# A change to a kernel

A Trainium2 kernel in raw Bass. Each change is traced through the code before it is run; then its result is given, and at the end why.

## The inputs

From the reference program:

~~~python
kernel_name = 'mk_cond_resid_d1_seqx_r4_c2baba'
_drawn_inputs = setup_inputs
def setup_inputs(seed: int=0):
    np.random.seed(seed)
    _w = jnp.asarray
    def _rec_inputs():
        import jax
        import jax.numpy as jnp
        _rk = jax.random.key(seed)
        x = 7.22e-05 + 1 * jax.random.normal(jax.random.fold_in(_rk, 1), (2, 1024, 256), jnp.float32)
        _lenS = 1024 - jax.random.randint(jax.random.fold_in(_rk, 7), (2,), 0, max(1, 1024 // 4) + 1, jnp.int32)
        _lenS2 = 1024 - jax.random.randint(jax.random.fold_in(_rk, 8), (2,), 0, max(1, 1024 // 4) + 1, jnp.int32)
        cond_2048 = 0.997298 + 0.498944 * jax.random.normal(jax.random.fold_in(_rk, 11), (2, 512), jnp.float32)
        return (x, cond_2048)
    x, cond_2048 = _rec_inputs()
    def _L0_cond_setup():
        import jax, jax.numpy as jnp
        import numpy as np
        EPS_IN = 1e-05
        EPS_DM = 1e-08
        def _dcoef(weight, style):
            return jax.lax.rsqrt(jnp.einsum('oi,bi->bo', jnp.square(weight), jnp.square(style)) + EPS_DM)
        key = jax.random.key(seed)
        ks = jax.random.split(key, 7)
        B, S, H = (8, 256, 256)
        lim = 1.0 / np.sqrt(H)
        u = lambda k, shp: jax.random.uniform(k, shp, jnp.float32, -lim, lim)
        return {'x': jax.random.normal(ks[0], (B, S, H), jnp.float32), 'q_weight': u(ks[1], (H, H)), 'k_weight': u(ks[2], (H, H)), 'v_weight': u(ks[3], (H, H)), 'w_weight': u(ks[4], (H, H)), 'u_weight': u(ks[5], (H, H)), 'styles': jax.random.normal(ks[6], (B, 2 * H), jnp.float32) * 0.5 + 1.0, 'num_heads': 16}
    _L0_cond_all = _L0_cond_setup()
    _L0_cond_in = {k: v for k, v in _L0_cond_all.items() if k in ('q_weight', 'k_weight', 'v_weight', 'w_weight', 'u_weight')}
    del _L0_cond_all
    return {'x': x, 'cond_2048': cond_2048, 'L0_cond_q_weight': _L0_cond_in['q_weight'], 'L0_cond_k_weight': _L0_cond_in['k_weight'], 'L0_cond_v_weight': _L0_cond_in['v_weight'], 'L0_cond_w_weight': _L0_cond_in['w_weight'], 'L0_cond_u_weight': _L0_cond_in['u_weight']}
def setup_inputs(seed=0):
    import zlib
    import numpy as np
    out = dict(_drawn_inputs(seed))
    spreads = {}
    factors = {}
    for name, (base, spread) in spreads.items():
        noise = np.random.default_rng([zlib.crc32(name.encode()), seed]).standard_normal(out[name].shape)
        drawn = base * np.exp(spread * noise) if base else spread * noise
        out[name] = jnp.asarray(drawn.astype(out[name].dtype))
    for name, factor in factors.items():
        out[name] = (out[name] * factor).astype(out[name].dtype)
    return out
~~~

## The kernel

This version passes the check below. Parts that the changes do not touch are left out, as marked.

~~~python
from contextlib import ExitStack
import concourse.bass as bass
from concourse import mybir
F32 = mybir.dt.float32
BF16 = mybir.dt.bfloat16
ALU = mybir.AluOpType
ACT = mybir.ActivationFunctionType
AX = mybir.AxisListType
P = 128
NH = 16
Q, K, V, W, U = range(5)
Q_PIECES = (0, 1, 2, 0, 1, 0)
K_PIECES = (0, 0, 0, 1, 1, 2)
def cond_attention(nc: bass.Bass, x, cond, wq, wk, wv, ww, wu, out):
    B, S, H = x.shape
    D = H // NH
    HH = H // P
    TB = S // P
    NT = B * TB
    G = B * HH
    HG = NH // HH
    PG = HG // 2
    PAIRS = G * PG
    HEADS = 2 * PAIRS
    C = S // 512
    KR = len(Q_PIECES) * D
    ROWS = KR + 3
    VW = 2 * D
    STEPS = TB
    CH = TB * C
    EARLY = 3
    SCALE = float(D) ** -0.5
    x_v = x.rearrange("b (t p) h -> p (b t) h", p=P)
    out_v = out.rearrange("b (t p) h -> p (b t) h", p=P)
    w_in = (wq, wk, wv, ww, wu)
    piece_dram = [nc.dram_tensor(n, (G, HG, 3, D, S), BF16, kind="Internal").ap()
                  for n in ("q_pieces", "k_pieces")]
    den_dram = nc.dram_tensor("denominators", (HEADS, S), F32, kind="Internal").ap()
    rec_dram = nc.dram_tensor("reciprocals", (HEADS, S), F32, kind="Internal").ap()
    with ExitStack() as ctx:
        def sb(name, shape, dt):
            return ctx.enter_context(nc.sbuf_tensor(name, shape, dt))
        def sem(name):
            return ctx.enter_context(nc.semaphore(name))
        ps = ctx.enter_context(nc.psum_tensor("ps", [P, 8, 512], F32))
        MAX_BANKS, ST_BANK, PV_BANK = 3, 3, 7
        JOB_BANKS = 5
        X = sb("X", [P, NT, H], F32)
        xs = sb("xs", [P, NT, H], F32)
        xT = sb("xT", [P, HH, B * S], F32)
        Vall = sb("Vall", [P, G, TB, P], F32)
        prob = sb("prob", [P, 4, 2, S], F32)
        qst = sb("qst", [P, 4, 2, S], BF16)
        kst = sb("kst", [P, 4, 2, S], BF16)
        vbuf = sb("vbuf", [P, PG, TB, 2, VW], F32)
        ob = sb("ob", [P, 2, 512], F32)
        Wr = sb("Wr", [P, 5, HH, H], F32)
        Wsc = sb("Wsc", [P, 2, HH, H], F32)
        WT = sb("WT", [P, 3, HH, H], F32)
        WUT = sb("WUT", [P, 2, B, HH, H], F32)
        Mb = sb("Mb", [P, B, HH, H], F32)
        shared = sb("shared", [P, 7 * S], F32)
        AT = shared[:, 0:G * S].rearrange("p (g t) -> p g t", g=G)
        RD = shared[:, G * S:(G + 3) * S].rearrange("p (g t) -> p g t", g=3)
        full = shared[:, 0:2 * S].rearrange("p (i t) -> p i t", i=2)
        rest = shared[:, 2 * S:4 * S].rearrange("p (i t) -> p i t", i=2)
        pieces = shared[:, 4 * S:7 * S].bitcast(BF16).rearrange("p (i c t) -> p i c t", i=2, c=3)
# ... lines 68 to 70 left out
        dsum = sb("dsum", [P, 5, B, HH], F32)
        dcoef = sb("dcoef", [P, 5, B, HH], F32)
# ... lines 73 to 77 left out
        minus_half = sb("minus_half", [P, 5 * G], F32)
# ... lines 79 to 83 left out
        mpc = sb("mpc", [P, 2, 3, TB], BF16)
        mT = sb("mT", [3 * TB, 4, P], BF16)
        junk = shared[:, 2 * S:2 * S + H]
        den = xs[:, 4, 0:(G - 1) * S * HG // P]
        denl = xs[:, 5, 0:S * HG // P]
        yb = xs[:, 0:4]
        warm = sb("warm", [P, 1], F32)
        zeros = sb("zeros", [P, TB], F32)
        x_loaded = [sem(f"x_loaded{b}") for b in range(B)]
# ... lines 93 to 95 left out
        styled, squared = sem("styled"), sem("squared")
        dcoef_ready, vs2_ready = sem("dcoef_ready"), sem("vs2_ready")
# ... lines 98 to 100 left out
        split_rest, split_last = sem("split_rest"), sem("split_last")
        stored = [sem(f"stored{i}") for i in range(2)]
        stack_loaded = [sem(f"stack_loaded{i}") for i in range(4)]
# ... lines 104 to 106 left out
        mrow_loaded = [sem(f"mrow_loaded{i}") for i in range(4)]
        st_done, exp_done, pv_done = sem("st_done"), sem("exp_done"), sem("pv_done")
        v_ready, pv_free = sem("v_ready"), sem("pv_free")
        ob_moved = [sem(f"ob_moved{i}") for i in range(2)]
        ones_ready = sem("ones_ready")
        den_loaded, rec_ready, rec_stored, rd_loaded, at_ready = (
            sem("den_loaded"), sem("rec_ready"), sem("rec_stored"), sem("rd_loaded"), sem("at_ready"))
        y_done, y_added = sem("y_done"), sem("y_added")
        y_stored = [sem(f"y_stored{i}") for i in range(4)]
        jobs = [("wt", w) for w in (Q, K, V)]
        jobs += [("xt", t) for t in range(TB // 2)]
# ... lines 118 to 123 left out
        jobs += [("wu", i, b) for b in range(B) for i in range(2)]
        jobs += [("m", b) for b in range(B)]
        on_dve = [j[0] in ("wu", "m") for j in jobs]
        FIRST_CHUNK = 15
        def chunks_after(n):
            last = len(jobs) - 1
            if n < FIRST_CHUNK:
                return []
            at = 2 * (n - FIRST_CHUNK)
            upto = EARLY * CH + 4 if n == last else min(at + 2, EARLY * CH + 4)
            return [divmod(i, CH) for i in range(at, upto)]
        def emptied(eng, n):
            count = sum(d == on_dve[n] for d in on_dve[:n + 1])
            eng.wait_ge(job_dve if on_dve[n] else job_act, count)
        def qk_index(g, m):
            return 2 * g + m
        block = ctx.enter_context(nc.Block())
        @block.sync
        def _(sp):
            sp.dma_start(cb[:, 0], cond[0].rearrange("(s h) -> s h", s=2).partition_broadcast(P)).then_inc(cond_loaded, 16)
            sp.dma_start(cb[:, 1], cond[1].rearrange("(s h) -> s h", s=2).partition_broadcast(P)).then_inc(cond_loaded, 16)
            sp.dma_start(X[:, 0:TB], x_v[:, 0:TB]).then_inc(x_loaded[0], 16)
            for w in (V, W, U):
                sp.dma_start(Wr[:, w], w_in[w].rearrange("(a p) h -> p a h", p=P)).then_inc(w_loaded[w], 16)
            for b in range(B):
                with nc.allow_non_contiguous_dma(reason="one style for each partition"):
                    sp.dma_start(s2col[:, b], cond[b, H:2 * H].rearrange("(a p) -> p a", p=P)).then_inc(s2_loaded, 16)
            sp.dma_start(X[:, TB:NT], x_v[:, TB:NT]).then_inc(x_loaded[1], 16)
            def store_pieces(g, m):
                i = qk_index(g, m)
                sp.wait_ge(split_last, i + 1)
                for c in range(3):
                    sp.dma_start(piece_dram[m][g, :, c], pieces[:, i % 2, c]).then_inc(stored[i % 2], 16)
            def load_stacks(g, j):
                for m, stack in ((Q, qst), (K, kst)):
                    src = piece_dram[m][g, 2 * j:2 * j + 2].rearrange("h c d t -> (c d) h t")
                    if m == Q:
                        runs = ((0, 0, 3), (3, 0, 2), (5, 0, 1))
                    else:
                        runs = tuple((r, K_PIECES[r], 1) for r in range(6))
                    for row, piece, n in runs:
                        sp.dma_start(stack[row * D:(row + n) * D, j], src[piece * D:(piece + n) * D]).then_inc(stack_loaded[j], 16)
            def move_mrow(h, hg):
                sp.wait_ge(mrow_copied, h + 1)
                for c in range(3):
                    sp.dma_start(qst[KR + c:KR + c + 1, hg // 2, hg % 2].rearrange("o (a t) -> o a t", a=TB),
                                 mT[c * TB:(c + 1) * TB, hg % 4]).then_inc(mrow_loaded[hg // 2], 16)
            def move_output(g, j):
                sp.wait_ge(pv_free, g * PG + j + 2)
                for hd in range(2):
                    for c in range(C):
                        row = 32 * (2 * hd + c)
                        sp.dma_start(AT[(2 * j + hd) * D:(2 * j + hd + 1) * D, g, c * 512:(c + 1) * 512],
                                     ob[row:row + D, j % 2]).then_inc(ob_moved[j % 2], 16)
                sp.dma_start(den_dram[bass.ds(g * HG + 2 * j, 2)].rearrange("h (c t) -> (h c) t", c=C),
                             ob[D:P:32, j % 2]).then_inc(ob_moved[j % 2], 16)
            for g in range(G):
                for m in (Q, K):
                    store_pieces(g, m)
                if g == 0:
                    sp.wait_ge(stored[0], 48)
                    sp.wait_ge(stored[1], 48)
                    load_stacks(0, 0)
                    load_stacks(0, 1)
            move_mrow(0, 0)
            move_mrow(1, 1)
            for i in range(2):
                sp.wait_ge(stored[i], 48 * G)
            def pair(g, j, final):
                p = g * PG + j
                if not final or j < 2:
                    sp.wait_ge(st_done, 2 * STEPS * p + 1)
                    load_stacks(g + (j + 2) // PG, (j + 2) % PG)
                if not final or j < 3:
                    move_mrow(2 * p + 2, (2 * j + 2) % HG)
                    move_mrow(2 * p + 3, (2 * j + 3) % HG)
                move_output(g, j)
            with sp.Fori(0, G - 1) as g:
                for j in range(PG):
                    pair(g, j, False)
            def reciprocals(g0, n, tile, k):
                rows = slice(g0 * HG, (g0 + n) * HG)
                flat = den_dram[rows].rearrange("h t -> (h t)").rearrange("(p f) -> p f", p=P)
                back = rec_dram[rows].rearrange("h t -> (h t)").rearrange("(p f) -> p f", p=P)
                sp.dma_start(tile, flat).then_inc(den_loaded, 16)
                sp.wait_ge(rec_ready, k + 1)
                sp.dma_start(back, tile).then_inc(rec_stored, 16)
                sp.wait_ge(rec_stored, 16 * (k + 1))
                for i in range(n):
                    g = g0 + i
                    for h in range(HG):
                        sp.dma_start(RD[h * D:(h + 1) * D, i],
                                     rec_dram[g * HG + h].partition_broadcast(D)).then_inc(rd_loaded, 16)
            for i in range(2):
                sp.wait_ge(ob_moved[i], 16 * 5 * 2 * (G - 1))
            pair(G - 1, 0, True)
            pair(G - 1, 1, True)
            reciprocals(0, G - 1, den, 0)
            pair(G - 1, 2, True)
            pair(G - 1, 3, True)
            for i in range(2):
                sp.wait_ge(ob_moved[i], 16 * 5 * 2 * G)
            sp.wait_ge(at_ready, G - 1)
            reciprocals(G - 1, 1, denl, 1)
        @block.gpsimd
        def _(pool):
            own = 0
# ... lines 231 to 242 left out
            def inverse_roots(b):
                t = slice(b * TB, (b + 1) * TB)
                pool.wait_ge(var_ready, b + 1)
                nc.gpsimd.tensor_scalar(vareps[:, t], mv[:, t, 1], 1e-5, None, ALU.add).then_inc(pool_own, 1)
                pool.wait_ge(pool_own, 4 + b)
                nc.gpsimd.tensor_tensor(rstd[:, t], vareps[:, t], minus_half[:, 0:TB], ALU.pow).then_inc(rstd_ready, 1)
            inverse_roots(0)
            flat = dsum[:].rearrange("p w b a -> p (w b a)")
            pool.wait_ge(squared, 5 * G)
            nc.gpsimd.tensor_scalar(flat, flat, 1e-8, None, ALU.add).then_inc(dcoef_ready, 1)
            pool.wait_ge(dcoef_ready, 1)
            nc.gpsimd.tensor_tensor(dcoef[:].rearrange("p w b a -> p (w b a)"), flat, minus_half[:], ALU.pow).then_inc(dcoef_ready, 1)
            pool.wait_ge(dcoef_ready, 2)
            pool.wait_ge(s2_loaded, 32)
            nc.gpsimd.tensor_tensor(vs2[:].rearrange("p b a -> p (b a)"), dcoef[:, V].rearrange("p b a -> p (b a)"),
                                    s2col[:].rearrange("p b a -> p (b a)"), ALU.mult).then_inc(vs2_ready, 1)
            def split_max(h, hb):
                pool.wait_ge(negmax_ready, h + 1)
                nc.gpsimd.tensor_tensor(mpc[:, hb, 0], nm[:, hb], zeros[:], ALU.add).then_inc(msplit_own, 1)
                pool.wait_ge(msplit_own, 4 * h + 1)
# ... lines 263 to 269 left out
            def values(g, j):
                nc.gpsimd.tensor_copy(vbuf[:, j, :, :, 0:D],
                                      Vall[:, g, :, 2 * j * D:2 * (j + 1) * D].rearrange("p t (h d) -> p t h d", h=2)
                                      ).then_inc(v_ready, 1)
            for n, job in enumerate(jobs):
                if job[0] == "xt" and job[1] == TB // 2:
                    inverse_roots(1)
                if job[0] == "qk" and job[3] == C - 1:
                    i = qk_index(job[1], job[2])
                    pool.wait_ge(split_rest, 2 * (i + 1))
                    nc.gpsimd.tensor_tensor(pieces[:, i % 2, 2], rest[:, i % 2], pieces[:, i % 2, 1],
                                            ALU.subtract).then_inc(split_last, 1)
                if job == ("v", TB // 2 - 1):
# ... lines 283 to 303 left out
        def _(dve):
            own = [0]
            def after(ins):
                own[0] += 1
                ins.then_inc(dve_own, 1)
                dve.wait_ge(dve_own, own[0])
            def norm_stats(b):
                t = slice(b * TB, (b + 1) * TB)
                dve.wait_ge(x_loaded[b], 16)
                after(nc.vector.tensor_tensor(xs[:, t], X[:, t], cb[:, b, 0:1].to_broadcast([P, TB, H]), ALU.mult))
                for i in range(b * TB, (b + 1) * TB):
                    last = nc.vector.bn_stats(stats[:, i], xs[:, i])
                after(last)
                for i in range(b * TB, (b + 1) * TB):
                    last = nc.vector.bn_aggr(mv[:, i], stats[:, i])
                last.then_inc(var_ready, 1)
            def norm_apply(b):
                dve.wait_ge(rstd_ready, b + 1)
                for i in range(b * TB, (b + 1) * TB):
                    nc.vector.tensor_scalar(xs[:, i], xs[:, i], mv[:, i, 0:1], rstd[:, i:i + 1],
                                            ALU.subtract, ALU.mult).then_inc(xhat_ready, 1)
            def style(n, w, b):
                dve.wait_ge(w_loaded[w], 16)
                if n >= 2:
                    dve.wait_ge(squared, HH * (n - 1))
                part = 0 if w in (Q, K, V) else 1
                nc.vector.tensor_tensor(wsty[:, n % 2], Wr[:, w], cb[:, b, part:part + 1].to_broadcast([P, HH, H]),
                                        ALU.mult).then_inc(styled, 1)
            dve.wait_ge(cond_loaded, 32)
            norm_stats(0)
            for n in range(4):
                style(n, n // B, n % B)
            norm_apply(0)
            for n in range(4, 5 * B):
                style(n, n // B, n % B)
            def reduce_chunk(h, i, hb):
                bank = (i if i < 6 else i + 1) % MAX_BANKS
                dve.wait_ge(chunk_done, h * CH + i + 1)
                nc.vector.tensor_reduce(mx[:, hb, i // C, i % C:i % C + 1], ps[:, bank], AX.X, ALU.max).then_inc(max_done, 1)
                if i == CH - 1:
                    dve.wait_ge(max_done, (h + 1) * CH)
                    nc.vector.tensor_reduce(nm[:, hb], mx[:, hb], AX.X, ALU.max, negate=True).then_inc(negmax_ready, 1)
            for n, job in enumerate(jobs):
                if job == ("xt", TB // 2):
                    norm_stats(1)
                    norm_apply(1)
                if job[0] == "qk" and job[3] == C - 1:
                    i = qk_index(job[1], job[2])
                    emptied(dve, n)
                    if i >= 2:
                        dve.wait_ge(split_last, i - 1)
                        dve.wait_ge(stored[i % 2], 48 * (i // 2))
                    nc.vector.tensor_tensor(rest[:, i % 2], full[:, i % 2], pieces[:, i % 2, 0],
                                            ALU.subtract).then_inc(split_rest, 1)
                    dve.wait_ge(split_rest, 2 * i + 1)
                    nc.vector.tensor_copy(pieces[:, i % 2, 1], rest[:, i % 2]).then_inc(split_rest, 1)
                if job[0] == "wu":
                    _, i, b = job
                    dve.wait_ge(job_done, n + 1)
# ... lines 363 to 386 left out
                for k in range(2):
                    for i in range(CH):
                        reduce_chunk(2 * r + (EARLY + 1 + k), i, k)
            def normalise(groups, tile, k):
                dve.wait_ge(den_loaded, 16 * (k + 1))
                nc.vector.reciprocal(tile, tile).then_inc(rec_ready, 1)
                dve.wait_ge(rd_loaded, 16 * HG * (groups[-1] + 1))
                for i, g in enumerate(groups):
                    nc.vector.tensor_tensor(AT[:, g], AT[:, g], RD[:, i], ALU.mult).then_inc(at_ready, 1)
            def add(t):
                dve.wait_ge(y_done, t + 1)
                if t >= 4:
                    dve.wait_ge(y_stored[t % 4], 16 * (t // 4))
                nc.vector.tensor_tensor(yb[:, t % 4], ps[:, t % 3, 0:H], X[:, t], ALU.add).then_inc(y_added, 1)
            normalise(range(G - 1), den, 0)
            for t in range(TB):
                add(t)
            normalise([G - 1], denl, 1)
            for t in range(TB, NT):
                add(t)
        @block.scalar
        def _(act):
            act.wait_ge(ident_ready, 1)
# ... lines 410 to 412 left out
            def squares(n, w, b):
                act.wait_ge(styled, n + 1)
                for a in range(HH):
                    if n or a:
                        act.wait_ge(squared, HH * n + a)
                    nc.scalar.activation(junk, wsty[:, n % 2, a], ACT.Square,
                                         accum_out=dsum[:, w, b, a:a + 1]).then_inc(squared, 1)
            def copy_mrow(h, hq):
                act.wait_ge(turned, h + 1)
                nc.scalar.copy(mT[:, hq], ps[0:3 * TB, 6 % MAX_BANKS].bitcast(BF16)[:, 0:P]).then_inc(mrow_copied, 1)
            for n, job in enumerate(jobs):
                if n in (3, 7):
                    for k in (range(4) if n == 3 else range(4, 5 * B)):
                        squares(k, k // B, k % B)
                bank = ST_BANK + n % JOB_BANKS
                if job[0] in ("wt", "xt", "qk", "v"):
                    act.wait_ge(job_done, n + 1)
# ... lines 430 to 434 left out
                if job[0] == "qk":
                    _, g, m, c = job
                    i = qk_index(g, m)
                    act.wait_ge(dcoef_ready, 2)
                    if i >= 2:
                        act.wait_ge(split_rest, 2 * (i - 1))
                        act.wait_ge(stored[i % 2], 48 * (i // 2))
                    col = slice(c * 512, (c + 1) * 512)
                    scale = dcoef[:, m, g // HH, g % HH:g % HH + 1]
                    nc.scalar.activation(full[:, i % 2, col], ps[:, bank], ACT.Copy, scale=scale)
# ... lines 445 to 449 left out
                        last = nc.scalar.copy(Vall[:, b * HH + a, t % TB:t % TB + 2],
                                              ps[:, bank].rearrange("p (t o) -> p t o", t=2)[:, :, a * P:(a + 1) * P])
                    last.then_inc(job_act, 1)
                for h, i in chunks_after(n):
                    if i == 5 and h:
                        copy_mrow(h - 1, (h - 1) % 4)
            def exps(n, s):
# ... lines 457 to 462 left out
            def pair(i, half, p, last_m):
                for s in range(1, STEPS):
                    exps(p * STEPS + s, s)
                    if s == 1 and (last_m is None or 2 * p + 2 <= last_m):
                        copy_mrow(2 * p + 2, (2 * half + 2) % 4)
                    if s == 5 and (last_m is None or 2 * p + 3 <= last_m):
                        copy_mrow(2 * p + 3, (2 * half + 3) % 4)
                if last_m is None or p < PAIRS - 1:
                    exps((p + 1) * STEPS, 0)
                act.wait_ge(pv_done, (p + 1) * STEPS)
                if last_m is None or p >= 2:
                    act.wait_ge(ob_moved[half], 80 * i)
                nc.scalar.copy(ob[:, half], ps[:, PV_BANK]).then_inc(pv_free, 1)
# ... lines 476 to 489 left out
        def _(pe):
# ... lines 491 to 504 left out
            def turn_max(h, hb, own_chunks):
                pe.wait_ge(negmax_split, h + 1)
                pe.wait_ge(max_done, own_chunks)
                nc.tensor.transpose(ps[0:3 * TB, 6 % MAX_BANKS].bitcast(BF16)[:, 0:P],
                                    mpc[:, hb].rearrange("p c t -> p (c t)"), identb[:]).then_inc(turned, 1)
            def chunk(h, i, slot, hd, first=False):
                form_chunk(h, i, slot, hd, first)
                if i == 5 and not first:
                    turn_max(h - 1, 1 - hd, h * CH + 4)
            def stack_ready(g, j):
                pe.wait_ge(stack_loaded[j], 16 * 9 * (g + 1))
            pe.wait_ge(ident_ready, 1)
            for n, job in enumerate(jobs):
                bank = ST_BANK + n % JOB_BANKS
# ... lines 519 to 569 left out
            def half_scores(n, s, slot, hd):
                if not isinstance(n, int) or n >= 1:
                    pe.wait_ge(exp_done, 2 * n + hd - 1)
                for c in range(C):
                    last = nc.tensor.matmul(ps[:, ST_BANK + 2 * hd + c], kst[0:ROWS, slot, hd, s * P:(s + 1) * P],
                                            qst[0:ROWS, slot, hd, c * 512:(c + 1) * 512], start=True, stop=True)
                last.then_inc(st_done, 1)
            def weigh_values(n, s, j):
                pe.wait_ge(exp_done, 2 * n + 2)
                for hd in range(2):
                    for c in range(C):
                        row = 32 * (2 * hd + c)
                        last = nc.tensor.matmul(ps[row:row + VW, PV_BANK], vbuf[:, j, s, hd],
                                                prob[:, s % 4, hd, c * 512:(c + 1) * 512],
                                                start=(s == 0), stop=(s == STEPS - 1), tile_position=(0, row))
                last.then_inc(pv_done, 1)
            def step(g, j, s, final):
# ... lines 587 to 590 left out
                if final and k >= HG:
                    head_chunks = []
                if s == 0:
                    pe.wait_ge(mrow_loaded[j], 96 * (g + 1))
                if s == 4 and head_chunks:
                    stack_ready(g + k // HG, (k % HG) // 2)
                half_scores(n, s, j, 0)
                for h, slot, hd, i in head_chunks[:2]:
                    chunk(h, i, slot, hd)
                half_scores(n, s, j, 1)
                for h, slot, hd, i in head_chunks[2:]:
                    chunk(h, i, slot, hd)
                if final and k == HG and s == 5:
                    turn_max(HEADS - 1, 1, HEADS * CH)
                if s == 1:
                    pe.wait_ge(v_ready, p + 1)
                    pe.wait_ge(pv_free, p + 1)
                if s >= 1:
                    weigh_values(n - 1, s - 1, j)
            def first_step(g, j, final):
                step(g, j, 0, final)
                weigh_values((g * PG + j) * STEPS - 1, STEPS - 1, (j - 1) % PG)
            for n in range(len(jobs) - JOB_BANKS, len(jobs)):
                emptied(pe, n)
            pe.wait_ge(ones_ready, 2)
            pe.wait_ge(mrow_loaded[0], 96)
            half_scores(0, 0, 0, 0)
            half_scores(0, 0, 0, 1)
            def group(g, final):
                for j in range(PG):
                    for s in range(1, STEPS):
                        step(g, j, s, final)
                    if j < PG - 1:
                        first_step(g, j + 1, final)
                    elif not final:
                        first_step(g + 1, 0, False)
                    else:
                        weigh_values(PAIRS * STEPS - 1, STEPS - 1, PG - 1)
            with pe.Fori(0, G - 1) as g:
                group(g, False)
            group(G - 1, True)
            def result(t):
                b = t // TB
                if t >= 3:
                    pe.wait_ge(y_added, t - 2)
                for a in range(HH):
                    nc.tensor.matmul(ps[:, t % 3, 0:H], xT[:, a, t * P:(t + 1) * P], Mb[:, b, a],
                                     start=(a == 0), stop=False)
                for a in range(HH):
                    last = nc.tensor.matmul(ps[:, t % 3, 0:H], AT[:, b * HH + a, (t % TB) * P:(t % TB + 1) * P],
                                            WUT[:, 0, b, a], start=False, stop=(a == HH - 1))
                last.then_inc(y_done, 1)
            pe.wait_ge(at_ready, G - 1)
            for t in range(TB):
                result(t)
            pe.wait_ge(at_ready, G)
            for t in range(TB, NT):
                result(t)
_INS = ["x", "cond_2048", "L0_cond_q_weight", "L0_cond_k_weight", "L0_cond_v_weight", "L0_cond_w_weight",
        "L0_cond_u_weight"]
_OUTS = [((2, 1024, 256), "float32")]
def kernel(**inputs):
# ... lines 653 to 658 left out
    for name in _INS:
        a = _np.ascontiguousarray(inputs[name])
        arrays[f"in_{name}_dram"] = a
        args.append(nc.dram_tensor(f"in_{name}_dram", a.shape, _mybir.dt.from_np(a.dtype), kind="ExternalInput").ap())
    for i, (shape, dtype) in enumerate(_OUTS):
        dt = _mybir.dt.from_np(_np.dtype(dtype))
        args.append(nc.dram_tensor(f"out_{i}_dram", shape, dt, kind="ExternalOutput").ap())
# ... lines 666 to 670 left out
~~~

## The check

Each version is built for the chip and then run in the instruction-level simulator with its race detector on. The run must end, and the outputs must be finite and agree with the reference within bounds. A version can fail by a data race, a semaphore race, a deadlock, NaN or inf, wrong values, a read of memory that it has not written, or a refusal by the build. The simulator fills memory that was never written with NaN and refuses most reads of bytes that still belong to an earlier tile. The race detector takes semaphore waits and drains, with what follows from them, as order. Queue order serves between TensorE's matmuls and transposes, except in the row-tile case below; on another engine it does not order a compute instruction's write after an earlier compute instruction's read, whatever the distance. It also counts as data races, when nothing orders them, two engines on one PSUM bank and 32-partition quadrant, reads included; two matmuls from different row tiles of one tiling mode into one bank and quadrant; and two Pool instructions in which different Q7 cores both read or both write the same 16 partitions, the cores being counted from each operand's start partition. A wait on an engine's compute instruction covers its earlier compute instructions. Most reads of SBUF or PSUM bytes last written under another tensor's name are refused, padding included.

## Change 1, to the kernel above

~~~diff
--- before.py
+++ after.py
@@ -29,11 +29,12 @@
     STEPS = TB
     CH = TB * C
     EARLY = 3
+    RUN = 16 * len(Q_PIECES)
     SCALE = float(D) ** -0.5
     x_v = x.rearrange("b (t p) h -> p (b t) h", p=P)
     out_v = out.rearrange("b (t p) h -> p (b t) h", p=P)
     w_in = (wq, wk, wv, ww, wu)
-    piece_dram = [nc.dram_tensor(n, (G, HG, 3, D, S), BF16, kind="Internal").ap()
+    piece_dram = [nc.dram_tensor(n, (G, HG, KR // D, D, S), BF16, kind="Internal").ap()
                   for n in ("q_pieces", "k_pieces")]
     den_dram = nc.dram_tensor("denominators", (HEADS, S), F32, kind="Internal").ap()
     rec_dram = nc.dram_tensor("reciprocals", (HEADS, S), F32, kind="Internal").ap()
@@ -84,8 +85,9 @@
         mpc = sb("mpc", [P, 2, 3, TB], BF16)
         mT = sb("mT", [3 * TB, 4, P], BF16)
         junk = shared[:, 2 * S:2 * S + H]
-        den = xs[:, 4, 0:(G - 1) * S * HG // P]
-        denl = xs[:, 5, 0:S * HG // P]
+        denf = xs[:, 4, 0:S * (HEADS - 4) // P]
+        denl = xs[:, 5, 0:S * 2 // P]
+        rlast = xs[:, 6:8].rearrange("p a h -> p (a h)")
         yb = xs[:, 0:4]
         warm = sb("warm", [P, 1], F32)
         zeros = sb("zeros", [P, TB], F32)
@@ -111,6 +113,7 @@
         ones_ready = sem("ones_ready")
         den_loaded, rec_ready, rec_stored, rd_loaded, at_ready = (
             sem("den_loaded"), sem("rec_ready"), sem("rec_stored"), sem("rd_loaded"), sem("at_ready"))
+        rd_last, split_second, dcoef_own = sem("rd_last"), sem("split_second"), sem("dcoef_own")
         y_done, y_added = sem("y_done"), sem("y_added")
         y_stored = [sem(f"y_stored{i}") for i in range(4)]
         jobs = [("wt", w) for w in (Q, K, V)]
@@ -124,50 +127,51 @@
         jobs += [("wu", i, b) for b in range(B) for i in range(2)]
         jobs += [("m", b) for b in range(B)]
         on_dve = [j[0] in ("wu", "m") for j in jobs]
-        FIRST_CHUNK = 15
+        FIRST_CHUNK = 21
         def chunks_after(n):
             last = len(jobs) - 1
             if n < FIRST_CHUNK:
                 return []
-            at = 2 * (n - FIRST_CHUNK)
-            upto = EARLY * CH + 4 if n == last else min(at + 2, EARLY * CH + 4)
-            return [divmod(i, CH) for i in range(at, upto)]
+            total, at = EARLY * CH + 4, 3 * (n - FIRST_CHUNK)
+            return [divmod(i, CH) for i in range(min(at, total), total if n == last else min(at + 3, total))]
         def emptied(eng, n):
             count = sum(d == on_dve[n] for d in on_dve[:n + 1])
             eng.wait_ge(job_dve if on_dve[n] else job_act, count)
         def qk_index(g, m):
             return 2 * g + m
+        LAST_BANKS = (3, 4, 5, 6, 7, 0, 1, 2)
         block = ctx.enter_context(nc.Block())
         @block.sync
         def _(sp):
             sp.dma_start(cb[:, 0], cond[0].rearrange("(s h) -> s h", s=2).partition_broadcast(P)).then_inc(cond_loaded, 16)
             sp.dma_start(cb[:, 1], cond[1].rearrange("(s h) -> s h", s=2).partition_broadcast(P)).then_inc(cond_loaded, 16)
-            sp.dma_start(X[:, 0:TB], x_v[:, 0:TB]).then_inc(x_loaded[0], 16)
+            for t in range(0, TB, TB // 2):
+                sp.dma_start(X[:, t:t + TB // 2], x_v[:, t:t + TB // 2]).then_inc(x_loaded[0], 16)
             for w in (V, W, U):
                 sp.dma_start(Wr[:, w], w_in[w].rearrange("(a p) h -> p a h", p=P)).then_inc(w_loaded[w], 16)
             for b in range(B):
                 with nc.allow_non_contiguous_dma(reason="one style for each partition"):
                     sp.dma_start(s2col[:, b], cond[b, H:2 * H].rearrange("(a p) -> p a", p=P)).then_inc(s2_loaded, 16)
-            sp.dma_start(X[:, TB:NT], x_v[:, TB:NT]).then_inc(x_loaded[1], 16)
+            for t in range(TB, NT, TB // 2):
+                sp.dma_start(X[:, t:t + TB // 2], x_v[:, t:t + TB // 2]).then_inc(x_loaded[1], 16)
             def store_pieces(g, m):
                 i = qk_index(g, m)
-                sp.wait_ge(split_last, i + 1)
-                for c in range(3):
-                    sp.dma_start(piece_dram[m][g, :, c], pieces[:, i % 2, c]).then_inc(stored[i % 2], 16)
+                for run, c in sorted(enumerate((Q_PIECES, K_PIECES)[m]), key=lambda rc: rc[1]):
+                    if c == 0:
+                        emptied(sp, jobs.index(("qk", g, m, C - 1)))
+                    elif c == 1:
+                        sp.wait_ge(split_second, i + 1)
+                    else:
+                        sp.wait_ge(split_last, i + 1)
+                    sp.dma_start(piece_dram[m][g, :, run], pieces[:, i % 2, c]).then_inc(stored[i % 2], 16)
             def load_stacks(g, j):
                 for m, stack in ((Q, qst), (K, kst)):
-                    src = piece_dram[m][g, 2 * j:2 * j + 2].rearrange("h c d t -> (c d) h t")
-                    if m == Q:
-                        runs = ((0, 0, 3), (3, 0, 2), (5, 0, 1))
-                    else:
-                        runs = tuple((r, K_PIECES[r], 1) for r in range(6))
-                    for row, piece, n in runs:
-                        sp.dma_start(stack[row * D:(row + n) * D, j], src[piece * D:(piece + n) * D]).then_inc(stack_loaded[j], 16)
+                    sp.dma_start(stack[0:KR, j], piece_dram[m][g, 2 * j:2 * j + 2].rearrange("h c d t -> (c d) h t")
+                                 ).then_inc(stack_loaded[j], 16)
             def move_mrow(h, hg):
                 sp.wait_ge(mrow_copied, h + 1)
-                for c in range(3):
-                    sp.dma_start(qst[KR + c:KR + c + 1, hg // 2, hg % 2].rearrange("o (a t) -> o a t", a=TB),
-                                 mT[c * TB:(c + 1) * TB, hg % 4]).then_inc(mrow_loaded[hg // 2], 16)
+                sp.dma_start(qst[KR:ROWS, hg // 2, hg % 2].rearrange("c (a t) -> c a t", a=TB),
+                             mT[:, hg % 4]).then_inc(mrow_loaded[hg // 2], 16)
             def move_output(g, j):
                 sp.wait_ge(pv_free, g * PG + j + 2)
                 for hd in range(2):
@@ -181,50 +185,63 @@
                 for m in (Q, K):
                     store_pieces(g, m)
                 if g == 0:
-                    sp.wait_ge(stored[0], 48)
-                    sp.wait_ge(stored[1], 48)
+                    sp.wait_ge(stored[0], RUN)
+                    sp.wait_ge(stored[1], RUN)
                     load_stacks(0, 0)
                     load_stacks(0, 1)
             move_mrow(0, 0)
             move_mrow(1, 1)
             for i in range(2):
-                sp.wait_ge(stored[i], 48 * G)
-            def pair(g, j, final):
+                sp.wait_ge(stored[i], RUN * G)
+            def rows(g, j):
                 p = g * PG + j
-                if not final or j < 2:
-                    sp.wait_ge(st_done, 2 * STEPS * p + 1)
-                    load_stacks(g + (j + 2) // PG, (j + 2) % PG)
-                if not final or j < 3:
-                    move_mrow(2 * p + 2, (2 * j + 2) % HG)
-                    move_mrow(2 * p + 3, (2 * j + 3) % HG)
+                move_mrow(2 * p + 2, (2 * j + 2) % HG)
+                move_mrow(2 * p + 3, (2 * j + 3) % HG)
+            def pair(g, j):
+                p = g * PG + j
+                rows(g, j)
+                sp.wait_ge(st_done, 2 * STEPS * (p + 1) + 1)
+                load_stacks(g + (j + 3) // PG, (j + 3) % PG)
                 move_output(g, j)
+            sp.wait_ge(st_done, 1)
+            load_stacks(0, 2)
             with sp.Fori(0, G - 1) as g:
                 for j in range(PG):
-                    pair(g, j, False)
-            def reciprocals(g0, n, tile, k):
-                rows = slice(g0 * HG, (g0 + n) * HG)
-                flat = den_dram[rows].rearrange("h t -> (h t)").rearrange("(p f) -> p f", p=P)
-                back = rec_dram[rows].rearrange("h t -> (h t)").rearrange("(p f) -> p f", p=P)
+                    pair(g, j)
+            def reciprocals(h0, n, tile, k):
+                flat = den_dram[h0:h0 + n].rearrange("h t -> (h t)").rearrange("(p f) -> p f", p=P)
+                back = rec_dram[h0:h0 + n].rearrange("h t -> (h t)").rearrange("(p f) -> p f", p=P)
                 sp.dma_start(tile, flat).then_inc(den_loaded, 16)
                 sp.wait_ge(rec_ready, k + 1)
                 sp.dma_start(back, tile).then_inc(rec_stored, 16)
                 sp.wait_ge(rec_stored, 16 * (k + 1))
-                for i in range(n):
-                    g = g0 + i
-                    for h in range(HG):
-                        sp.dma_start(RD[h * D:(h + 1) * D, i],
-                                     rec_dram[g * HG + h].partition_broadcast(D)).then_inc(rd_loaded, 16)
+            def spread(h, n, slot):
+                sp.dma_start(RD[h % HG * D:(h % HG + n) * D, slot],
+                             rec_dram[h:h + n].unsqueeze(1).to_broadcast([n, D, S])).then_inc(rd_loaded, 16)
+            rows(G - 1, 0)
+            sp.wait_ge(st_done, 2 * STEPS * ((G - 1) * PG + 1) + 1)
+            load_stacks(G - 1, 3)
+            move_output(G - 1, 0)
+            rows(G - 1, 1)
+            move_output(G - 1, 1)
             for i in range(2):
-                sp.wait_ge(ob_moved[i], 16 * 5 * 2 * (G - 1))
-            pair(G - 1, 0, True)
-            pair(G - 1, 1, True)
-            reciprocals(0, G - 1, den, 0)
-            pair(G - 1, 2, True)
-            pair(G - 1, 3, True)
-            for i in range(2):
-                sp.wait_ge(ob_moved[i], 16 * 5 * 2 * G)
-            sp.wait_ge(at_ready, G - 1)
-            reciprocals(G - 1, 1, denl, 1)
+                sp.wait_ge(ob_moved[i], 16 * 5 * (2 * G - 1))
+            rows(G - 1, 2)
+            reciprocals(0, HEADS - 4, denf, 0)
+            for g in range(G - 1):
+                spread(g * HG, HG, g)
+            move_output(G - 1, 2)
+            sp.wait_ge(ob_moved[0], 16 * 5 * 2 * G)
+            reciprocals(HEADS - 4, 2, denl, 1)
+            sp.wait_ge(at_ready, 1)
+            spread((G - 1) * HG, 6, 0)
+            move_output(G - 1, 3)
+            sp.wait_ge(rec_ready, 3)
+            for hd in range(2):
+                for c in range(C):
+                    row = 32 * (2 * hd + c) + D
+                    sp.dma_start(RD[(6 + hd) * D:(7 + hd) * D, 0, c * 512:(c + 1) * 512],
+                                 rlast[row:row + D]).then_inc(rd_last, 16)
         @block.gpsimd
         def _(pool):
             own = 0
@@ -246,16 +263,21 @@
                 nc.gpsimd.tensor_scalar(vareps[:, t], mv[:, t, 1], 1e-5, None, ALU.add).then_inc(pool_own, 1)
                 pool.wait_ge(pool_own, 4 + b)
                 nc.gpsimd.tensor_tensor(rstd[:, t], vareps[:, t], minus_half[:, 0:TB], ALU.pow).then_inc(rstd_ready, 1)
+            def demodulate(w0, n, k):
+                at = slice(w0, w0 + n)
+                sums, roots = (a[:, at].rearrange("p w b a -> p (w b a)") for a in (dsum, dcoef))
+                pool.wait_ge(squared, G * (w0 + n))
+                nc.gpsimd.tensor_scalar(sums, sums, 1e-8, None, ALU.add).then_inc(dcoef_own, 1)
+                pool.wait_ge(dcoef_own, k + 1)
+                nc.gpsimd.tensor_tensor(roots, sums, minus_half[:, 0:G * n], ALU.pow).then_inc(dcoef_ready, 1)
+            demodulate(Q, 2, 0)
             inverse_roots(0)
-            flat = dsum[:].rearrange("p w b a -> p (w b a)")
-            pool.wait_ge(squared, 5 * G)
-            nc.gpsimd.tensor_scalar(flat, flat, 1e-8, None, ALU.add).then_inc(dcoef_ready, 1)
-            pool.wait_ge(dcoef_ready, 1)
-            nc.gpsimd.tensor_tensor(dcoef[:].rearrange("p w b a -> p (w b a)"), flat, minus_half[:], ALU.pow).then_inc(dcoef_ready, 1)
+            demodulate(V, 3, 1)
             pool.wait_ge(dcoef_ready, 2)
             pool.wait_ge(s2_loaded, 32)
             nc.gpsimd.tensor_tensor(vs2[:].rearrange("p b a -> p (b a)"), dcoef[:, V].rearrange("p b a -> p (b a)"),
                                     s2col[:].rearrange("p b a -> p (b a)"), ALU.mult).then_inc(vs2_ready, 1)
+            inverse_roots(1)
             def split_max(h, hb):
                 pool.wait_ge(negmax_ready, h + 1)
                 nc.gpsimd.tensor_tensor(mpc[:, hb, 0], nm[:, hb], zeros[:], ALU.add).then_inc(msplit_own, 1)
@@ -272,11 +294,9 @@
                                       Vall[:, g, :, 2 * j * D:2 * (j + 1) * D].rearrange("p t (h d) -> p t h d", h=2)
                                       ).then_inc(v_ready, 1)
             for n, job in enumerate(jobs):
-                if job[0] == "xt" and job[1] == TB // 2:
-                    inverse_roots(1)
                 if job[0] == "qk" and job[3] == C - 1:
                     i = qk_index(job[1], job[2])
-                    pool.wait_ge(split_rest, 2 * (i + 1))
+                    pool.wait_ge(split_second, i + 1)
                     nc.gpsimd.tensor_tensor(pieces[:, i % 2, 2], rest[:, i % 2], pieces[:, i % 2, 1],
                                             ALU.subtract).then_inc(split_last, 1)
                 if job == ("v", TB // 2 - 1):
@@ -309,7 +329,7 @@
                 dve.wait_ge(dve_own, own[0])
             def norm_stats(b):
                 t = slice(b * TB, (b + 1) * TB)
-                dve.wait_ge(x_loaded[b], 16)
+                dve.wait_ge(x_loaded[b], 32)
                 after(nc.vector.tensor_tensor(xs[:, t], X[:, t], cb[:, b, 0:1].to_broadcast([P, TB, H]), ALU.mult))
                 for i in range(b * TB, (b + 1) * TB):
                     last = nc.vector.bn_stats(stats[:, i], xs[:, i])
@@ -330,12 +350,16 @@
                 nc.vector.tensor_tensor(wsty[:, n % 2], Wr[:, w], cb[:, b, part:part + 1].to_broadcast([P, HH, H]),
                                         ALU.mult).then_inc(styled, 1)
             dve.wait_ge(cond_loaded, 32)
+            for n in range(2 * B):
+                style(n, n // B, n % B)
             norm_stats(0)
-            for n in range(4):
+            for n in range(2 * B, 4 * B):
                 style(n, n // B, n % B)
             norm_apply(0)
-            for n in range(4, 5 * B):
+            for n in range(4 * B, 5 * B):
                 style(n, n // B, n % B)
+            norm_stats(1)
+            norm_apply(1)
             def reduce_chunk(h, i, hb):
                 bank = (i if i < 6 else i + 1) % MAX_BANKS
                 dve.wait_ge(chunk_done, h * CH + i + 1)
@@ -344,19 +368,13 @@
                     dve.wait_ge(max_done, (h + 1) * CH)
                     nc.vector.tensor_reduce(nm[:, hb], mx[:, hb], AX.X, ALU.max, negate=True).then_inc(negmax_ready, 1)
             for n, job in enumerate(jobs):
-                if job == ("xt", TB // 2):
-                    norm_stats(1)
-                    norm_apply(1)
                 if job[0] == "qk" and job[3] == C - 1:
                     i = qk_index(job[1], job[2])
                     emptied(dve, n)
                     if i >= 2:
                         dve.wait_ge(split_last, i - 1)
-                        dve.wait_ge(stored[i % 2], 48 * (i // 2))
                     nc.vector.tensor_tensor(rest[:, i % 2], full[:, i % 2], pieces[:, i % 2, 0],
                                             ALU.subtract).then_inc(split_rest, 1)
-                    dve.wait_ge(split_rest, 2 * i + 1)
-                    nc.vector.tensor_copy(pieces[:, i % 2, 1], rest[:, i % 2]).then_inc(split_rest, 1)
                 if job[0] == "wu":
                     _, i, b = job
                     dve.wait_ge(job_done, n + 1)
@@ -387,23 +405,29 @@
                 for k in range(2):
                     for i in range(CH):
                         reduce_chunk(2 * r + (EARLY + 1 + k), i, k)
-            def normalise(groups, tile, k):
-                dve.wait_ge(den_loaded, 16 * (k + 1))
-                nc.vector.reciprocal(tile, tile).then_inc(rec_ready, 1)
-                dve.wait_ge(rd_loaded, 16 * HG * (groups[-1] + 1))
-                for i, g in enumerate(groups):
-                    nc.vector.tensor_tensor(AT[:, g], AT[:, g], RD[:, i], ALU.mult).then_inc(at_ready, 1)
-            def add(t):
+            def add(t, bank):
                 dve.wait_ge(y_done, t + 1)
                 if t >= 4:
                     dve.wait_ge(y_stored[t % 4], 16 * (t // 4))
-                nc.vector.tensor_tensor(yb[:, t % 4], ps[:, t % 3, 0:H], X[:, t], ALU.add).then_inc(y_added, 1)
-            normalise(range(G - 1), den, 0)
+                nc.vector.tensor_tensor(yb[:, t % 4], ps[:, bank, 0:H], X[:, t], ALU.add).then_inc(y_added, 1)
+            dve.wait_ge(den_loaded, 16)
+            nc.vector.reciprocal(denf, denf).then_inc(rec_ready, 1)
+            for g in range(G - 1):
+                dve.wait_ge(rd_loaded, 16 * (G - 1))
+                nc.vector.tensor_tensor(AT[:, g], AT[:, g], RD[:, g], ALU.mult).then_inc(at_ready, 1)
+            dve.wait_ge(den_loaded, 32)
+            nc.vector.reciprocal(denl, denl).then_inc(rec_ready, 1)
+            dve.wait_ge(pv_free, PAIRS + 1)
+            nc.vector.reciprocal(rlast, ob[:, (PAIRS - 1) % 2]).then_inc(rec_ready, 1)
             for t in range(TB):
-                add(t)
-            normalise([G - 1], denl, 1)
+                add(t, t % 3)
+            dve.wait_ge(rd_loaded, 16 * G)
+            dve.wait_ge(rd_last, 64)
+            for i in range(2):
+                dve.wait_ge(ob_moved[i], 80 * 2 * G)
+            nc.vector.tensor_tensor(AT[:, G - 1], AT[:, G - 1], RD[:, 0], ALU.mult).then_inc(at_ready, 1)
             for t in range(TB, NT):
-                add(t)
+                add(t, LAST_BANKS[t - TB])
         @block.scalar
         def _(act):
             act.wait_ge(ident_ready, 1)
@@ -421,8 +445,8 @@
                 act.wait_ge(turned, h + 1)
                 nc.scalar.copy(mT[:, hq], ps[0:3 * TB, 6 % MAX_BANKS].bitcast(BF16)[:, 0:P]).then_inc(mrow_copied, 1)
             for n, job in enumerate(jobs):
-                if n in (3, 7):
-                    for k in (range(4) if n == 3 else range(4, 5 * B)):
+                if n == 0 or n == 7:
+                    for k in (range(2 * B) if n == 0 else range(2 * B, 5 * B)):
                         squares(k, k // B, k % B)
                 bank = ST_BANK + n % JOB_BANKS
                 if job[0] in ("wt", "xt", "qk", "v"):
@@ -435,10 +459,10 @@
                 if job[0] == "qk":
                     _, g, m, c = job
                     i = qk_index(g, m)
-                    act.wait_ge(dcoef_ready, 2)
+                    act.wait_ge(dcoef_ready, 1)
                     if i >= 2:
-                        act.wait_ge(split_rest, 2 * (i - 1))
-                        act.wait_ge(stored[i % 2], 48 * (i // 2))
+                        act.wait_ge(split_rest, i - 1)
+                        act.wait_ge(stored[i % 2], RUN * (i // 2))
                     col = slice(c * 512, (c + 1) * 512)
                     scale = dcoef[:, m, g // HH, g % HH:g % HH + 1]
                     nc.scalar.activation(full[:, i % 2, col], ps[:, bank], ACT.Copy, scale=scale)
@@ -450,6 +474,10 @@
                         last = nc.scalar.copy(Vall[:, b * HH + a, t % TB:t % TB + 2],
                                               ps[:, bank].rearrange("p (t o) -> p t o", t=2)[:, :, a * P:(a + 1) * P])
                     last.then_inc(job_act, 1)
+                if n and jobs[n - 1][0] == "qk" and jobs[n - 1][3] == C - 1:
+                    i = qk_index(jobs[n - 1][1], jobs[n - 1][2])
+                    act.wait_ge(split_rest, i + 1)
+                    nc.scalar.copy(pieces[:, i % 2, 1], rest[:, i % 2]).then_inc(split_second, 1)
                 for h, i in chunks_after(n):
                     if i == 5 and h:
                         copy_mrow(h - 1, (h - 1) % 4)
@@ -512,7 +540,7 @@
                 if i == 5 and not first:
                     turn_max(h - 1, 1 - hd, h * CH + 4)
             def stack_ready(g, j):
-                pe.wait_ge(stack_loaded[j], 16 * 9 * (g + 1))
+                pe.wait_ge(stack_loaded[j], 32 * (g + 1))
             pe.wait_ge(ident_ready, 1)
             for n, job in enumerate(jobs):
                 bank = ST_BANK + n % JOB_BANKS
@@ -591,14 +619,14 @@
                 if final and k >= HG:
                     head_chunks = []
                 if s == 0:
-                    pe.wait_ge(mrow_loaded[j], 96 * (g + 1))
+                    pe.wait_ge(mrow_loaded[j], 32 * (g + 1))
                 if s == 4 and head_chunks:
                     stack_ready(g + k // HG, (k % HG) // 2)
                 half_scores(n, s, j, 0)
-                for h, slot, hd, i in head_chunks[:2]:
+                for h, slot, hd, i in head_chunks[:1]:
                     chunk(h, i, slot, hd)
                 half_scores(n, s, j, 1)
-                for h, slot, hd, i in head_chunks[2:]:
+                for h, slot, hd, i in head_chunks[1:3]:
                     chunk(h, i, slot, hd)
                 if final and k == HG and s == 5:
                     turn_max(HEADS - 1, 1, HEADS * CH)
@@ -607,13 +635,14 @@
                     pe.wait_ge(pv_free, p + 1)
                 if s >= 1:
                     weigh_values(n - 1, s - 1, j)
-            def first_step(g, j, final):
-                step(g, j, 0, final)
-                weigh_values((g * PG + j) * STEPS - 1, STEPS - 1, (j - 1) % PG)
+                elif not (isinstance(p, int) and p == 0):
+                    weigh_values(n - 1, STEPS - 1, (j - 1) % PG)
+                for h, slot, hd, i in head_chunks[3:]:
+                    chunk(h, i, slot, hd)
             for n in range(len(jobs) - JOB_BANKS, len(jobs)):
                 emptied(pe, n)
             pe.wait_ge(ones_ready, 2)
-            pe.wait_ge(mrow_loaded[0], 96)
+            pe.wait_ge(mrow_loaded[0], 32)
             half_scores(0, 0, 0, 0)
             half_scores(0, 0, 0, 1)
             def group(g, final):
@@ -621,31 +650,36 @@
                     for s in range(1, STEPS):
                         step(g, j, s, final)
                     if j < PG - 1:
-                        first_step(g, j + 1, final)
+                        step(g, j + 1, 0, final)
                     elif not final:
-                        first_step(g + 1, 0, False)
+                        step(g + 1, 0, 0, False)
                     else:
                         weigh_values(PAIRS * STEPS - 1, STEPS - 1, PG - 1)
             with pe.Fori(0, G - 1) as g:
                 group(g, False)
             group(G - 1, True)
-            def result(t):
+            def part(t, bank, chunks):
                 b = t // TB
+                for a in chunks:
+                    if a < HH:
+                        left, right = xT[:, a, t * P:(t + 1) * P], Mb[:, b, a]
+                    else:
+                        left, right = AT[:, b * HH + a - HH, (t % TB) * P:(t % TB + 1) * P], WUT[:, 0, b, a - HH]
+                    last = nc.tensor.matmul(ps[:, bank, 0:H], left, right, start=(a == 0), stop=(a == 2 * HH - 1))
+                return last
+            pe.wait_ge(at_ready, G - 1)
+            for t in range(TB):
                 if t >= 3:
                     pe.wait_ge(y_added, t - 2)
-                for a in range(HH):
-                    nc.tensor.matmul(ps[:, t % 3, 0:H], xT[:, a, t * P:(t + 1) * P], Mb[:, b, a],
-                                     start=(a == 0), stop=False)
-                for a in range(HH):
-                    last = nc.tensor.matmul(ps[:, t % 3, 0:H], AT[:, b * HH + a, (t % TB) * P:(t % TB + 1) * P],
-                                            WUT[:, 0, b, a], start=False, stop=(a == HH - 1))
-                last.then_inc(y_done, 1)
-            pe.wait_ge(at_ready, G - 1)
-            for t in range(TB):
-                result(t)
+                part(t, t % 3, range(2 * HH)).then_inc(y_done, 1)
+            pe.wait_ge(pv_free, PAIRS + 1)
+            for i, bank in enumerate(LAST_BANKS):
+                if bank < 3:
+                    pe.wait_ge(y_added, TB)
+                part(TB + i, bank, range(2 * HH - 1))
             pe.wait_ge(at_ready, G)
-            for t in range(TB, NT):
-                result(t)
+            for i, bank in enumerate(LAST_BANKS):
+                part(TB + i, bank, [2 * HH - 1]).then_inc(y_done, 1)
 _INS = ["x", "cond_2048", "L0_cond_q_weight", "L0_cond_k_weight", "L0_cond_v_weight", "L0_cond_w_weight",
         "L0_cond_u_weight"]
 _OUTS = [((2, 1024, 256), "float32")]
~~~

### Trace

Constants: B=2, S=1024, H=256, D=16, HH=2, TB=8, NT=16, G=4, HG=8, PG=4, PAIRS=16, HEADS=32, C=2, KR=96, CH=16.

1. The diff in order.
- `RUN`=96; `piece_dram` grows from 3 to 6 pieces per head.
- `den` becomes `denf` (xs tile 4, 224 columns), `denl` has 16 columns, and `rlast` is xs tiles 6:8. New semaphores are `rd_last`, `split_second`, `dcoef_own`.
- `FIRST_CHUNK`=21, three chunks per job, and `LAST_BANKS`.
- SP: X loads are halved, stores go run by run, a stack takes one DMA per matrix, a max row takes one DMA, stacks load one pair later, and the tail is rewritten with `spread` and `rlast`.
- Pool: `demodulate` in two parts; `inverse_roots(1)` moves up; `split_last` now follows `split_second`.
- DVE: styles 0..3 come before `norm_stats(0)`, 4..7 before `norm_apply(0)`, 8..9 after; batch 1's norm moves ahead of the jobs; the piece 1 copy leaves; the tail is rewritten.
- ACT: squares run at n==0 and n==7; it takes over the piece 1 copy.
- PE: new stack and max-row counts, a new chunk split, and the last results in eight banks.

2. Stores. Each `store_pieces` issues six DMAs, 96 increments. i=0 fills `stored[0]` to 96, i=1 fills `stored[1]` to 96, and by i=7 both hold 384 = `RUN * G`. Piece 0 waits through `emptied(sp, ...)`, the same job_act count under which DVE reads piece 0. Pieces 1 and 2 wait on `split_second` and `split_last` at i+1. The counts agree.

3. Can ACT's new write of `pieces[:, i % 2, 1]` overtake a reader? For i=2, ACT has waited `stored[0] >= 96` at the qk job, so the DMAs of i=0 are done. Pool's read of piece 1 for i=0 is covered by `split_rest >= 3`, before which DVE waited `split_last >= 1`. DVE's next write to `rest` at i=4 needs `split_last >= 3`, which lies behind the copy of i=2 by way of `split_second`. `full` for i=2 waits `split_rest >= 1`. The removed DVE wait on `stored` guarded a write that DVE no longer makes.

4. Stacks and max rows. A slot gets two DMAs per group, so 32*(g+1) for `stack_loaded`. `mrow_loaded` gets two moves of 16 per group, also 32*(g+1). The row DMA goes from mT [24,128] to qst [3,8,128], 3072 elements each; row c takes partitions 8c..8c+7. The old form already paired [1,8,128] with [8,128].

5. Start of DVE. The new order is `for n in range(2 * B): style(...)`, `norm_stats(0)`, `for n in range(2 * B, 4 * B): style(...)`, `norm_apply(0)`. Inside `style`: `if n >= 2: dve.wait_ge(squared, HH * (n - 1))`. By hand:
- style 0, 1: no wait on squared.
- style 2: squared >= 2. style 3: >= 4.
- style 4: >= 6. style 5: >= 8.
- style 6: >= 10. style 7: >= 12.
Each `squares(n, ...)` gives HH=2 increments.

6. Who gives these? ACT: `if n == 0 or n == 7:` with `range(2 * B) if n == 0 else range(2 * B, 5 * B)`. At n=0 it runs squares 0..3, raising squared to 8. Styles 0..3 need only the loaded weights and squared up to 4, so this part flows, and styles 4 and 5 pass at 6 and 8. Style 6 wants 10, and the ninth increment is in squares(4), which ACT reaches only at n==7.

7. What must ACT finish before n==7? The printed list begins `("wt", w)` for three weights, then `("xt", t) for t in range(TB // 2)`, which puts xt 0..3 at n=3..6. For each of them ACT executes `act.wait_ge(job_done, n + 1)`. So squares(4) lies behind job_done for job 6, in ACT's program order.

8. Can PE finish jobs 3..6 without `norm_apply(0)`? PE's job bodies are left out. What is printed: norm_apply writes the normalised `xs` in place and increments `xhat_ready`; the normalised xs has no printed consumer before it is reused as `yb` and `denf`; xT is the activation that `result` uses. In the old code batch 1's norm sat just before `("xt", TB // 2)`, so xt 0..3 belong to batch 0 (two tiles each, as four jobs for eight tiles give). The transposes therefore have to follow the xhat_ready increments of norm_apply(0), each job those of its two tiles. No printed line raises `xhat_ready` elsewhere. If PE did not wait, it would race with norm_apply, which the passing version excludes.

9. The cycle: DVE stands at style 6 (squared >= 10, value 8); norm_apply(0) is behind it on the same engine; PE stands at job 3 for xhat_ready; ACT stands at job_done >= 4; squares(4) is behind that. Could Pool break it? `demodulate(Q, 2, 0)` passes at squared 8, inverse_roots(0) passes on var_ready 1, and `demodulate(V, 3, 1)` then waits for 20. Pool never increments squared or xhat_ready in the printed lines. Nothing breaks it.

10. Was the old order free of this? DVE ran styles 0..3, needing squared >= 4, then norm_apply(0), and only then styles 4..9. ACT supplied squares 0..3 at n==3, before xt 0. So the move of styles 4..7 ahead of `norm_apply(0)` is what makes the cycle, independent of timing.

11. Tail. `ob_moved` reaches 560 each after p=13 (seven pairs of 80), so heads 0..27 are in DRAM for `denf`. `denl` takes heads 28, 29 after `ob_moved[0] >= 640`. `spread(24, 6, 0)` overwrites RD slot 0 after `at_ready >= 1`. `rlast` reads ob slot 1 after pv_free 17, and rd_last reaches 4*16=64. The final AT multiply waits rd_loaded 64 (three plus one DMAs). These counts hold.

12. PE tail. Bank 7 is reused after pv_free 17, and banks 0..2 after `y_added >= 8`. Accumulation groups of t=8..15 each own a bank, so leaving them open harms nothing. The chunk split depends on lines of `step` that are left out.

13. Weighing: steps 5 to 9 give a circular wait at start-up, certain on every schedule, before any pieces are stored. An inferred link is PE's hidden wait on normalised xs, which the data flow demands. The forecast is a run that stops early, with DVE, ACT, PE and Pool all waiting.

Verdict before the run: it deadlocks (chance of passing: 4 in 100).

### Result

The version deadlocked.

~~~text
DeadlockException: Deadlock detected!
simulate(): machine quiescent with 28 timeline(s) still parked — deadlock:
  core 0 I-1389: parked on SemWait { wait: SyncWait { sync_type: semaphore, id: 121, ant_name: Some("job_done"), wait_mode: sem_ge_imm, wait_value: Some(4), wait_reg: None }, receive_overhead_ns: 8 }
  core 0 I-2106: parked on SemWait { wait: SyncWait { sync_type: semaphore, id: 119, ant_name: Some("xhat_ready"), wait_mode: sem_ge_imm, wait_value: Some(2), wait_reg: None }, receive_overhead_ns: 29 }
[cut]
~~~

## Trying a fix

Steps 5 to 9 found it. `job_done` at 4 matches ACT before job 3, `xhat_ready` at 2 likely PE; DVE's park is cut. A repair must put styles 6 and 7 after `norm_apply(0)`; V's styles, needing only 8, may stay ahead.

~~~diff
--- before.py
+++ after.py
@@ -354,8 +354,8 @@
                 style(n, n // B, n % B)
             norm_stats(0)
-            for n in range(2 * B, 4 * B):
+            for n in range(2 * B, 3 * B):
                 style(n, n // B, n % B)
             norm_apply(0)
-            for n in range(4 * B, 5 * B):
+            for n in range(3 * B, 5 * B):
                 style(n, n // B, n % B)
             norm_stats(1)
~~~

Styles 4 and 5 pass at `squared` 6 and 8, both supplied at n==0, so `norm_apply(0)` runs and jobs 3 to 6 can finish. ACT then reaches squares(4), and styles 6 to 9 follow; Pool gets its 20 before `inverse_roots(1)`. No count changes. The remaining risk is a second fault in the rewritten piece handoff, chunk split or tail, parts of which rest on left-out lines; their printed counts hold. Chance of passing: 80 in 100.

The patched version passed the check.

The run confirms that the wait cycle is gone: the patch cures the fault. The patched version was not run on a chip. It gives up only styles 6 and 7 ahead of `norm_apply(0)`. The cause's "A repair must" is too strong: ACT could instead take squares(4) to squares(7) before job 3's wait. Giving the `xhat_ready` wait to PE guessed at left-out lines. No run tested the chunk split or the tail alone.

## Why change 1 failed

The deciding rule comes from the code: each engine meets its waits in program order, and in the printed lines only ACT raises `squared` and only DVE raises `xhat_ready`. Before the change, `norm_apply(0)` came right after styles 0..3, which need at most 4. A chip would hang too (not run): the Trainium skill's page on debugging hangs names unsatisfiable semaphore waits as a cause.

The trace in hindsight. The forecast was right, and steps 5 to 9 decided it. Recounted, these numbers hold, as do 96 and 384 for `stored`, 20 for Pool, 560 and 640 for `ob_moved`, and 64 for `rd_loaded` and `rd_last`. Step 8 inferred PE's wait from data flow, since the job bodies are left out; the message agrees with it, though it does not name the engine. Step 12 left the chunk split open on lines of `step` not printed. The patched version keeps those hunks unaltered, so the check raised nothing against them or the tail. Step 10 is too wide: styles 6 and 7 alone close the cycle, and the patched version keeps 4 and 5 ahead of `norm_apply(0)`. Step 1's "stacks load one pair later" is false of any one stack: the load for pair q waits for `st_done` at 2*STEPS*(q-2)+1 both before and after the change.

To carry over. When work on one engine is moved ahead of an instruction that another engine's queue depends on, count the increments its waits need and find where in the supplier's program order each is issued. Here the supplier's ninth increment stood behind a job that needed the delayed instruction.
